# A change to a kernel

A Trainium2 kernel in raw Bass. Each change is traced through the code before it is run; then its result is given, and at the end why.

## The inputs

From the reference program:

~~~python
kernel_name = 'mk_gnn_resnorm_d4_gnn_r8_47b7a5'
~~~

The reference program's inputs, by name, type and shape:

~~~text
x: float32 [12500, 64]
src: int32 [412500]
dst: int32 [412500]
edge_attr_32: float32 [412500, 32]
edge_type_64: int32 [412500]
edge_weight1: float32 [412500, 1]
L0_gnn_basis: float32 [64, 64, 64]
L0_gnn_comp: float32 [64, 64]
L0_gnn_bias: float32 [64]
L0_gnn_res_w: float32 [64, 64]
L0_gnn_res_b: float32 [64]
L0_gnn_gamma: float32 [64]
L0_gnn_beta: float32 [64]
L1_gnn_W1: float32 [64, 128]
L1_gnn_b1: float32 [128]
L1_gnn_W2: float32 [128, 64]
L1_gnn_b2: float32 [64]
L2_gnn_mW1: float32 [160, 128]
L2_gnn_mb1: float32 [128]
L2_gnn_mW2: float32 [128, 64]
L2_gnn_mb2: float32 [64]
L2_gnn_uW1: float32 [128, 128]
L2_gnn_ub1: float32 [128]
L2_gnn_uW2: float32 [128, 64]
L2_gnn_ub2: float32 [64]
~~~

## The kernel

This version passes the check below. Parts that the changes do not touch are left out, as marked.

~~~python
import numpy as np
import concourse.bass as bass
from concourse import mybir
from contextlib import ExitStack
F32 = mybir.dt.float32
I32 = mybir.dt.int32
BF16 = mybir.dt.bfloat16
ALU = mybir.AluOpType
ACT = mybir.ActivationFunctionType
AX = mybir.AxisListType
N = 12500
E = 412500
P = 128
NT = 98
# ... lines 15 to 18 left out
NB = 124
# ... lines 20 to 27 left out
D = 112
HC = 3 * NT
HD = NT // 2 * D
GB = [(0, 7), (7, 7), (14, 6), (20, 6)]
RS = 7 * (W * NT + NT + P)
PC_N = 7
GRP = [(g * 4, min(4, NT - g * 4)) for g in range((NT + 3) // 4)]
EPS = 1e-5
def build(nc, x, xT, meta, dstp, d0, wgt, efT, base, ident, iota, basis, compT, l0v, res_wT,
          W1, l1b1, W2, l1b2, mW1, mb1, mW2, mb2, uW1, ub1, uW2, ub2, out):
    ctx = ExitStack()
    with ctx:
        def sb(name, shape, dt=F32):
            return ctx.enter_context(nc.sbuf_tensor(name, shape, dt))
# ... lines 42 to 49 left out
        Aj = [dram(f"Aj{h}", (NB, P, HD), BF16) for h in range(2)]
# ... lines 51 to 56 left out
        Z = sb("Z", [P, NT * 65])
# ... lines 58 to 68 left out
        big = sb("big", [P, 4 * K * P])
        G = [big[:, j * K * P:(j + 1) * K * P] for j in range(2)]
        OH = [big[:, (j + 2) * K * P:(j + 3) * K * P] for j in range(2)]
# ... lines 72 to 75 left out
        PT_ = ctx.enter_context(nc.psum_tensor("ps", [P, 4096], F32))
        PS = [PT_[:, 512 * i:512 * (i + 1)] for i in range(8)]
        x3 = X[:, :].rearrange("p (t f) -> p t f", f=64)
        z65 = Z[:, :].rearrange("p (t f) -> p t f", f=65)
        z3 = z65[:, :, 0:64]
        B3 = [big[:, NT * 64 * q:NT * 64 * (q + 1)].rearrange("p (t f) -> p t f", f=64) for q in range(2)]
# ... lines 82 to 86 left out
        def phase(names, body):
# ... lines 88 to 94 left out
            DENSE.update({n: ctx.enter_context(nc.semaphore(n)) for n in names if n not in DENSE})
            with ExitStack() as s:
                body(DENSE, s.enter_context(nc.Block()), s)
        PASS, used = {}, []
        def edge_phase(body, *swdge):
            names = ["sa", "sb", "st", "sv", "su", "sn", "sz", "sl", "sq", "sr", "sx", "sw", "sk",
                     "m0", "m1", "acc", "ix", "pool", "rel", "oh", "mul", "pe",
                     "w", "f0", "f1", "pre", "ag", "hp", "tr", "oT", "hd", "zf", "io", "pw",
                     "pr", "vw", "gb", "cm", "av", "as0", "as1",
                     "b0", "b1", "b2", "b3", "b4", "b5", "b6", "fr", "s1", "s2", "s3", "s4", "s5", "ce", "ct"]
# ... lines 105 to 110 left out
            else:
                PASS.update({n: ctx.enter_context(nc.semaphore("p_" + n)) for n in names})
            with ExitStack() as s:
                own = {n: ctx.enter_context(nc.semaphore(f"p{len(used)}_{n}")) for n in ("sg", "sh", "sc") + swdge}
                used.append(own)
                body(PASS | own, s.enter_context(nc.Block()), s)
# ... lines 117 to 126 left out
        def setup(sm, block, s):
            bas = big[0:64, 0:8192].rearrange("b (i o) -> b o i", o=64)
            cT = OH[1][0:64, 0:64]
            @block.sync
            def _(e):
                for h in range(2):
                    e.dma_start(big[0:64, 4096 * h:4096 * (h + 1)], basis).then_inc(sm["w"], 16)
# ... lines 134 to 161 left out
        def ytab(sm, block, s):
            def loc(name, shape, dt=F32):
                return s.enter_context(nc.sbuf_tensor(name, shape, dt))
# ... lines 165 to 171 left out
            Wt = [big[:, c * 512:(c + 1) * 512].rearrange("p (r o) -> p r o", o=8) for c in range(8)]
# ... lines 173 to 175 left out
            d0i, df = acc[:, 2 * NCH:3 * NCH + 1].bitcast(I32), Z[:, 0:NCH + 1]
# ... lines 177 to 206 left out
            def _(e):
# ... lines 208 to 210 left out
                outside = (lambda: nc.gpsimd.tensor_copy(da, di),
# ... lines 212 to 216 left out
                           lambda: nc.gpsimd.tensor_tensor(da, da, da, ALU.mult),
# ... lines 218 to 223 left out
                           lambda: nc.gpsimd.tensor_scalar(df, df, D - W + 0.5, None, ALU.is_gt),
# ... lines 225 to 303 left out
        def typed_pass(sm, block, s):
            table = Yd.rearrange("n (r o) -> (n r) o", o=64)
            def loc(name, shape, dt=F32):
                return s.enter_context(nc.sbuf_tensor(name, shape, dt))
            gv = [big[:, 1690 * j:1690 * (j + 1)].rearrange("p (k f) -> p k f", f=65) for j in range(2)]
            ohf = big[:, 3380:3380 + K * P]
            oh = ohf.rearrange("p (k n) -> p k n", n=P)
            aj = [Z[:, 0:NT * D // 2].bitcast(BF16), big[:, 6708:6708 + NT * D // 2].bitcast(BF16)]
            aw = [a.rearrange("p (c d) -> p c d", d=D) for a in aj]
# ... lines 313 to 325 left out
            def sync(e):
# ... lines 327 to 331 left out
                with e.Fori(0, NB // 2 - 1, 1) as i:
                    for j in range(2):
# ... lines 334 to 337 left out
                        for h in range(2):
                            e.dma_start(Aj[h][b], aj[j][:, HD * h:HD * (h + 1)]).then_inc(sm[f"as{j}"], 16)
                for j in range(2):
# ... lines 341 to 345 left out
                    for h in range(2):
                        e.dma_start(Aj[h][b], aj[j][:, HD * h:HD * (h + 1)]).then_inc(sm[f"as{j}"], 16)
# ... lines 348 to 360 left out
            def vector(e):
# ... lines 362 to 369 left out
                def prep(b, j, n):
                    e.wait_ge(sm[f"m{j}"], 32 * n)
                    nc.vector.scalar_tensor_tensor(out=ix[j][:, :], in0=mt[j][:, 0:K], scalar=float(NR),
                                                   in1=mt[j][:, K:2 * K], op0=ALU.mult, op1=ALU.add).then_inc(sm["ix"], 1)
# ... lines 374 to 382 left out
                    nc.vector.scalar_tensor_tensor(out=two(vw[j][:, :]), in0=two(vw[j][:, :]), scalar=float(NT),
                                                   in1=bc_t(cl[j][:, 0:K], 2, K), op0=ALU.mult,
# ... lines 385 to 396 left out
                    nc.vector.tensor_tensor(olo[r][:, 0:n, :], bc_t(iof[:, 0:P], n, P),
                                            bc_f(cl[j][:, K + k0:K + k0 + n], n, P), ALU.is_equal).then_inc(sm["gb"], 1)
                def add(b, j):
                    at = e.value_load(basei[0:1, bass.ds(b, 1)], min_val=0, max_val=N)
                    e.wait_ge(sm["pe"], b + 3)
                    e.wait_ge(sm["acc"], b + 2)
                    dst = acc[0:65, bass.ds(at, P)]
                    nc.vector.tensor_tensor(dst, dst, PS[j][0:65, 0:P], ALU.add).then_inc(sm["acc"], 1)
                def part(b, j, i, first):
                    e.wait_ge(sm["vw"], b + 1)
                    group(b, j, 0, first)
                    e.wait_ge(sm["av"], K * b + 2)
                    if not first:
                        e.wait_ge(sm["mul"], b)
                        e.wait_ge(sm["oh"], b)
                        e.wait_ge(sm["gb"], 4 * b)
                    prep(b + 1, 1 - j, i + 1 + j)
                    group(b, j, 1, first)
                    e.wait_ge(sm["pe"], b + 2)
                    nc.vector.tensor_tensor(oh, bc_t(iof[:, 0:P], K, P), bc_f(rl[j][:, 0:K], K, P),
                                            ALU.is_equal).then_inc(sm["oh"], 1)
                    group(b, j, 2, first)
                    if not first:
                        add(b - 1, 1 - j)
                    group(b, j, 3, first)
                    e.wait_ge(sm[f"g{j}"], 16 * K * i + 16 * K)
                    nc.vector.tensor_tensor(gv[j][:, :, 0:64], gv[j][:, :, 0:64], bc_f(pw[j], K, 64),
                                            ALU.mult).then_inc(sm["mul"], 1)
                e.sem_inc(sm["acc"], 2)
                e.wait_ge(sm["io"], W * NT // P + 3)
                prep(0, 0, 1)
                part(0, 0, 0, True)
                with e.Fori(0, NB // 2 - 1, 1) as i:
                    for j in (1, 0):
                        part(2 * i + 2 - j, j, i + 1 - j, False)
                part(NB - 1, 1, NB // 2 - 1, False)
                add(NB - 1, 1)
            def tensor(e):
                e.sem_inc(sm["pe"], 2)
                with e.Fori(0, NB // 2, 1) as i:
                    for j in range(2):
                        b = 2 * i + j
                        for g, (k0, n) in enumerate(GB):
                            e.wait_ge(sm["gb"], 4 * b + g + 1)
                            r = g % 2
                            for c in range(n):
                                k = k0 + c
                                q = 2 + 2 * (k % 2)
                                e.wait_ge(sm["av"], K * b + (k + 1))
                                nc.tensor.matmul(PS[q][:, 0:HC], olo[r][:, c, :], one[r][:, c, 0:HC], start=True, stop=False)
                                nc.tensor.matmul(PS[q + 1][:, 0:HC], olo[r][:, c, :], one[r][:, c, HC:2 * HC],
                                                 start=True, stop=True)
                                pr, pc = (r, c - 1) if c else (1 - r, GB[g - 1][1] - 1)
                                nc.tensor.matmul(PS[q][:, 0:NT], olo[pr][:, pc, :], oex[pr][:, pc, :],
                                                 start=False, stop=True).then_inc(sm["cm"], 1)
                        e.wait_ge(sm["mul"], b + 1)
                        e.wait_ge(sm["oh"], b + 1)
                        e.wait_ge(sm["acc"], b + 1)
                        for k in range(K):
                            last = nc.tensor.matmul(PS[j][0:65, 0:P], gv[j][:, k, :], oh[:, k, :],
                                                    start=(k == 0), stop=(k == K - 1))
                        last.then_inc(sm["pe"], 1)
            def scalar(e):
                e.sem_inc(sm["av"], 2)
                e.sem_inc(sm["as0"], 32)
                e.sem_inc(sm["as1"], 32)
                with e.Fori(0, NB // 2, 1) as i:
                    for j in range(2):
                        b = 2 * i + j
                        e.wait_ge(sm["vw"], b + 1)
                        e.wait_ge(sm[f"as{j}"], 32 * i + 32)
                        with e.Fori(0, K // 2, 1) as h:
                            for c in range(2):
                                at = e.value_load(rl[j][0:1, bass.ds(2 * h + (K + c), 1)], min_val=0, max_val=D - W)
                                e.wait_ge(sm["cm"], K * b + 2 * h + (c + 1))
                                e.wait_ge(sm["av"], K * b + 2 * h + (c + 2))
                                nc.scalar.activation(aw[j][:, :, bass.ds(at, W)].rearrange("p c (u d) -> p c u d", u=2),
                                                     cell[c], ACT.Copy).then_inc(sm["av"], 1)
            choose(sm, block, {"sync": sync, "gpsimd": gpsimd, "vector": vector, "tensor": tensor, "scalar": scalar},
                   general(sm, table, True, False))
# ... lines 477 to 497 stand in the diff
                    for c in range(PC_N + 2):
                        if c < PC_N:
                            nc.scalar.activation(wz[:, PC[c], 0:64], z3[:, PC[c], :], ACT.Copy).then_inc(sm["s1"], 1)
                        if 1 <= c <= PC_N:
                            e.wait_ge(sm["s2"], c)
                            nc.scalar.activation(wz[:, PC[c - 1], 64:128], z3[:, PC[c - 1], :], ACT.Copy).then_inc(sm["s3"], 1)
                        if c >= 2:
                            e.wait_ge(sm["s4"], c - 1)
                            nc.scalar.activation(wz[:, PC[c - 2], 128:192], z3[:, PC[c - 2], :],
                                                 ACT.Copy).then_inc(sm["s5"], 1)
# ... lines 508 to 513 stand in the diff
                    nc.vector.tensor_scalar(mk[:, :], mk[:, :], pcol[:, :], None, ALU.is_gt).then_inc(sm["ce"], 1)
                    for c in range(PC_N + 1):
                        if c < PC_N:
                            e.wait_ge(sm["s1"], c + 1)
                            nc.vector.tensor_tensor(z3[:, PC[c], :], z3[:, PC[c], :], wz[:, PC[c], 0:64],
                                                    ALU.subtract).then_inc(sm["s2"], 1)
                        if c:
                            e.wait_ge(sm["s3"], c)
                            nc.vector.tensor_tensor(z3[:, PC[c - 1], :], z3[:, PC[c - 1], :], wz[:, PC[c - 1], 64:128],
                                                    ALU.subtract).then_inc(sm["s4"], 1)
                    def add(b, j):
                        at = e.value_load(basei[0:1, bass.ds(b, 1)], min_val=0, max_val=N)
                        e.wait_ge(sm["tr"], b + 3)
                        e.wait_ge(sm["ct"], b + 2)
                        dst = acc[0:64, bass.ds(at, D)]
                        nc.vector.tensor_tensor(dst, dst, pt[j], ALU.add).then_inc(sm["ct"], 1)
                    def part(b, j, first):
                        if not first:
                            add(b - 1, 1 - j)
                        m = mk[0:D, bass.ds(b, 1)]
                        t = tt[j][0:D, :]
# ... lines 535 to 544 stand in the diff
                        part(2 * i + 1, 1, False)
                        part(2 * i + 2, 0, False)
                    part(NB - 1, 1, False)
                    add(NB - 1, 1)
                def tensor(e):
                    e.sem_inc(sm["tr"], 2)
                    e.sem_inc(sm["fr"], 3)
                    e.wait_ge(sm["s5"], PC_N)
                    e.sem_inc(sm["fr"], 1)
                    def turn(b, j):
                        e.wait_ge(sm["ce"], 3 * b + 9)
                        e.wait_ge(sm["ct"], b + 1)
                        nc.tensor.matmul(pt[j], tt[j][0:D, :], idt[0:D, 0:D], start=True, stop=True).then_inc(sm["tr"], 1)
                    def part(b, j, i, first):
                        e.wait_ge(sm["ce"], 3 * b + 3)
                        for h in range(2):
# ... lines 561 to 567 stand in the diff
                                turn(b - 1, 1 - j)
                    part(0, 0, 0, True)
                    with e.Fori(0, NB // 2 - 1, 1) as i:
                        part(2 * i + 1, 1, i, False)
                        part(2 * i + 2, 0, i + 1, False)
                    part(NB - 1, 1, NB // 2 - 1, False)
                    turn(NB - 1, 1)
                choose(sm, block, {"sync": sync, "vector": vector, "tensor": tensor, "scalar": scalar},
                       general(sm, table, False, False))
            return body
        def choose(sm, block, fast, slow):
            engines = {"sync": block.sync, "gpsimd": block.gpsimd, "vector": block.vector,
                       "tensor": block.tensor, "scalar": block.scalar}
            for name in engines:
                def run(e, name=name):
                    v = e.value_load(flagi[0:1, 0:1], min_val=0, max_val=NB * EB)
                    with e.If(v == 0):
                        if name in fast:
                            fast[name](e)
                    with e.Else():
                        if name in slow:
                            slow[name](e)
                engines[name](run)
        def general(sm, table, typed, wide):
            F = P if wide else 65 if typed else 64
            FG = P if wide else 64
            L = 11 if wide else 9
            msg, cur, Qg, new = (G[0][:, P * q:P * (q + 1)] for q in range(4))
            S, LT, dB, tmp = (G[1][:, P * q:P * (q + 1)] for q in range(4))
            dF, wS, cN, oF, efc, back = (G[1][:, 600:601], G[1][:, 601:602], G[1][:, 602:603], G[1][:, 603:604],
                                         G[1][0:32, 640:768], G[1][:, 768:896])
            mI, iS, iD, iO = (G[1][:, 610 + 4 * q:611 + 4 * q + 2 * (q == 0)].bitcast(I32) for q in range(4))
            zero = OH[0][:, 0:3168]
            def chunks(e, f):
                with e.Fori(0, NB, 1) as b:
                    with e.Fori(0, K, 1) as k:
                        f(b, k, b * K + k)
            def tiles(e, f):
                with e.Fori(0, NT, 1) as t:
                    f(t)
            def sync(e):
                e.wait_ge(sm["sz"], 1)
                for q in range(4):
                    e.dma_start(Ad.rearrange("(p a) f -> p (a f)", p=P)[:, 3168 * q:3168 * (q + 1)], zero).then_inc(sm["sw"], 16)
                if wide:
                    e.dma_start(wA[0:32, 0:128], mW1[128:160, :]).then_inc(sm["sw"], 16)
                else:
                    e.sem_inc(sm["sw"], 16)
                def f(b, k, c):
                    e.wait_ge(sm["sk"], c + 1)
                    e.dma_start(mI, meta[b][:, 0:3 * K].rearrange("p (s k) -> p s k", k=K)[:, :, bass.ds(k, 1)],
                                allow_slow_non_contiguous=True).then_inc(sm["sa"], 16)
                    e.dma_start(wS, wgt[b][:, bass.ds(k, 1)], allow_slow_non_contiguous=True).then_inc(sm["sa"], 16)
                    e.dma_start(efc, efT[b, bass.ds(k, 1)].rearrange("a f n -> (a f) n")).then_inc(sm["sa"], 16)
                chunks(e, f)
                e.wait_ge(sm["sk"], NB * K + 1)
                def g(t):
                    e.wait_ge(sm["sx"], t + 1)
                    e.dma_start(back, Ad[bass.ds(t * P, P), :]).then_inc(sm["sl"], 16)
                tiles(e, g)
                e.wait_ge(sm["sl"], NT * 16)
            def gpsimd(e):
                e.sem_inc(sm["sk"], 1)
                e.wait_ge(sm["sw"], 16 * 5)
                e.wait_ge(sm["sx"], 1)
                def f(b, k, c):
                    e.wait_ge(sm["sb"], c + 1)
                    e.sem_inc(sm["sq"], 1)
                    e.indirect_dma_start(msg[:, 0:FG], None, table,
                                         bass.IndirectOffsetOnAxis(ap=iS, axis=0)).then_inc(sm["sg"], 16)
                    e.indirect_dma_start(cur, None, Ad, bass.IndirectOffsetOnAxis(ap=iD, axis=0)).then_inc(sm["sh"], 16)
                    if wide:
                        e.indirect_dma_start(Qg, None, Qd, bass.IndirectOffsetOnAxis(ap=iD, axis=0)).then_inc(sm["si"], 16)
                    e.wait_ge(sm["sn"], c + 1)
                    e.sem_inc(sm["sq"], 1)
                    e.indirect_dma_start(Ad, bass.IndirectOffsetOnAxis(ap=iO, axis=0), new, None).then_inc(sm["sc"], 16)
                    e.wait_ge(sm["sc"], c * 16 + 16)
                    e.sem_inc(sm["sk"], 1)
                chunks(e, f)
            def tensor(e):
# ... lines 648 to 666 left out
            def vector(e):
# ... lines 668 to 674 left out
                def f(b, k, c):
# ... lines 676 to 681 left out
                    if typed:
                        nc.vector.scalar_tensor_tensor(out=iS, in0=mI[:, 0:1], scalar=float(NR), in1=mI[:, 1:2],
                                                       op0=ALU.mult, op1=ALU.add)
# ... lines 685 to 691 left out
                    link(nc.vector.tensor_tensor(tmp, S, LT, ALU.mult))
# ... lines 693 to 696 left out
                    link(nc.vector.tensor_tensor(oF, oF, cN, ALU.mult))
# ... lines 698 to 704 left out
                    elif typed:
                        nc.vector.tensor_scalar(msg[:, 0:64], msg[:, 0:64], wS, None, ALU.mult).then_inc(sm["sv"], 1)
# ... lines 707 to 716 left out
        PT = 14
        NPC = NT // PT
        PC = [slice(p * PT, (p + 1) * PT) for p in range(NPC)]
        ON_POOL = 2
        def ln_vector(e, link, sm, src, d, sq, pre=None):
            def step(p):
                if p < NPC:
# ... lines 724 to 727 left out
                    nc.vector.scalar_tensor_tensor(out=d[:, c, :], in0=bc_f(st1[:, c], PT), scalar=-1.0 / 64,
                                                   in1=src[:, c, :], op0=ALU.mult, op1=ALU.add).then_inc(sm["ld"], 1)
# ... lines 730 to 732 left out
                if p == NPC:
                    nc.vector.tensor_scalar(st2[:, :], st2[:, :], 1.0 / 64, EPS, ALU.mult, ALU.add).then_inc(sm["v"], 1)
# ... lines 735 to 741 left out
        def dense0(sm, block, s):
            xt = OH[0][:, 0:1536].rearrange("p (a n) -> p a n", a=3)
            tb = OH[1][:, 0:1536].rearrange("p (a n) -> p a n", a=6)
            PA, PR = (0, 1, 2), (3, 6, 7)
# ... lines 746 to 748 left out
            NG = len(GRP)
# ... lines 750 to 760 left out
            def _(e):
                nc.gpsimd.tensor_tensor(x3, x3, bc_t(vec(V_BET), NT, 64), ALU.add).then_inc(sm["xb"], 1)
                e.wait_ge(sm["dr"], 1)
                for p in range(NPC - ON_POOL, NPC):
                    nc.gpsimd.tensor_tensor(z3[:, PC[p], :], B3[1][:, PC[p], :], bc_f(dr[:, PC[p]], PT),
                                            ALU.mult).then_inc(sm["tp"], 1)
                for p in range(NPC):
                    last = nc.gpsimd.tensor_tensor(x3[:, PC[p], :], B3[1][:, PC[p], :], bc_f(st2[:, PC[p]], PT), ALU.mult)
                last.then_inc(sm["xb"], 1)
            @block.tensor
            def _(e):
                e.wait_ge(sm["w"], 32)
                e.wait_ge(sm["one"], 3)
                def stat(t0, n, src, bank, first, last):
                    full = n - 1 if t0 + n == NT else n
                    ins = nc.tensor.matmul(PS[bank][:, 0:full * 64], ones[:, :], src[:, t0:t0 + full, :],
                                           start=first, stop=last and full == n)
                    if full < n:
                        ins = nc.tensor.matmul(PS[bank][:, full * 64:n * 64], ones[0:LAST, :], src[0:LAST, NT - 1, :],
                                               start=first, stop=last)
                    return ins
                for g, (t0, n) in enumerate(GRP):
# ... lines 783 to 789 left out
                    for t in range(n):
                        last = nc.tensor.matmul(PS[PR[g % 3]][:, t * 64:t * 64 + 64], xt[:, g % 3, t * P:(t + 1) * P],
                                                wA[:, 0:64], start=True, stop=True)
                    last.then_inc(sm["pe"], 1)
# ... lines 794 to 796 left out
                for g in (NG - 2, NG - 1):
                    e.wait_ge(sm["y"], g + 1)
                    last = stat(*GRP[g], z3, 4, False, g == NG - 1)
                last.then_inc(sm["bn"], 1)
                for p in range(NPC):
                    e.wait_ge(sm["bq"], p + 1)
                    for h in range(2):
                        last = stat(p * PT + 7 * h, 7, sq3, 5, p + h == 0, p == NPC - 1 and h == 1)
                last.then_inc(sm["bn"], 1)
                to_acc(e, sm, 65)
            @block.vector
            def _(e):
# ... lines 809 to 826 left out
                link(nc.vector.tensor_scalar(bn[0], bn[0], 1.0 / N, None, ALU.mult))
# ... lines 828 to 834 left out
                nc.vector.tensor_scalar(bn[1], bn[1], 1.0 / N, EPS, ALU.mult, ALU.add).then_inc(sm["v"], 1)
                e.wait_ge(sm["r"], 1)
                link(nc.vector.reciprocal(bn[1], bn[1]))
                link(nc.vector.tensor_tensor(bn[1], bn[1], vec(V_GAM), ALU.mult))
                e.wait_ge(sm["xb"], 1)
                def pre(p):
                    c = PC[p]
                    link(nc.vector.tensor_tensor(z3[:, c, :], z3[:, c, :], bc_t(bn[1], PT, 64), ALU.mult))
# ... lines 843 to 848 left out
                nc.vector.tensor_tensor(dr, st2[:, :], dinv[:, :], ALU.mult).then_inc(sm["dr"], 1)
                e.wait_ge(sm["dr"], 1)
                nc.vector.tensor_copy(z65[:, :, 64:65], dg1.unsqueeze(2))
                for p in range(NPC - ON_POOL):
                    nc.vector.tensor_tensor(z3[:, PC[p], :], B3[1][:, PC[p], :], bc_f(dr[:, PC[p]], PT),
                                            ALU.mult).then_inc(sm["tv"], 1)
# ... lines 855 to 884 left out
        def to_acc(e, sm, F):
            for g, (t0, n) in enumerate(GRP):
# ... lines 887 to 889 left out
                for t in range(n):
                    last = nc.tensor.transpose(PS[6 + g % 2][0:F, t * P:(t + 1) * P], z65[:, t0 + t, 0:F], idt[:, :])
                last.then_inc(sm["at"], 1)
# ... lines 893 to 897 left out
        def dense1(sm, block, s):
            hT = [OH[1][:, 512 * q:512 * q + 512] for q in range(2)]
            d2 = OH[0][:, 0:NT]
            NG = len(GRP)
# ... lines 902 to 920 left out
            def _(e):
# ... lines 922 to 928 left out
                def second(g):
# ... lines 930 to 933 left out
                    for t in range(n):
                        last = nc.tensor.matmul(PS[2 + g % 2][:, t * 64:t * 64 + 64], hT[g % 2][:, t * P:(t + 1) * P],
                                                wB[:, 0:64], start=True, stop=True)
                    last.then_inc(sm["q"], 1)
                def third(g):
# ... lines 939 to 942 left out
                    for t in range(n):
                        last = nc.tensor.transpose(PS[4 + g % 2][0:64, t * P:(t + 1) * P], z3[:, t0 + t, :], idt[:, :])
                    last.then_inc(sm["t"], 1)
# ... lines 946 to 950 left out
            def _(e):
                link = chain(e, sm["a"])
                nc.vector.memset(wA[64:128, 0:128], 0.0).then_inc(sm["zw"], 1)
                link(nc.vector.tensor_tensor(d2, dinv[:, :], dinv[:, :], ALU.mult))
                for g, (t0, n) in enumerate(GRP):
                    e.wait_ge(sm["q"], g + 1)
                    r = PS[2 + g % 2][:, 0:n * 64].rearrange("p (t f) -> p t f", f=64)
                    nc.vector.tensor_tensor(z3[:, t0:t0 + n, :], r, bc_f(d2[:, t0:t0 + n], n, 64),
                                            ALU.mult).then_inc(sm["z"], 1)
# ... lines 960 to 972 left out
        def dense1b(sm, block, s):
            xT2 = [wB[:, :], wC[:, :]]
            pq = [G[0][:, 1024 * q:1024 * q + 1024].rearrange("p (t f) -> p t f", f=256) for q in range(3)]
            sq3 = big[:, 3200:3200 + NT * 64].rearrange("p (t f) -> p t f", f=64)
            NG = len(GRP)
# ... lines 978 to 994 left out
            def _(e):
                for g, (t0, n) in enumerate(GRP):
                    if g >= 2:
                        e.wait_ge(sm["ev"], g - 1)
                    for t in range(n):
                        last = nc.tensor.transpose(PS[g % 2][:, t * P:(t + 1) * P], acc[:, (t0 + t) * P:(t0 + t + 1) * P],
                                                   idt[:, :])
                    last.then_inc(sm["pe"], 1)
                e.wait_ge(sm["w"], 32)
                def tr(g):
# ... lines 1005 to 1008 left out
                    for t in range(n):
                        last = nc.tensor.transpose(PS[g % 2][0:64, t * P:(t + 1) * P], x3[:, t0 + t, :], idt[:, :])
                    last.then_inc(sm["xt"], 1)
                e.wait_ge(sm["zq"], 4)
                tr(0)
                for g, (t0, n) in enumerate(GRP):
# ... lines 1015 to 1020 left out
                    for h in range(2):
                        for t in range(n):
                            last = nc.tensor.matmul(PS[2 + 2 * h + g % 2][:, t * P:(t + 1) * P],
                                                    xT2[g % 2][:, t * P:(t + 1) * P],
                                                    wA[:, h * P:(h + 1) * P], start=True, stop=True)
                        last.then_inc(sm["pp"], 1)
            @block.vector
            def _(e):
# ... lines 1029 to 1031 left out
                for g, (t0, n) in enumerate(GRP):
                    e.wait_ge(sm["pe"], g + 1)
                    a = PS[g % 2][:, 0:n * P].rearrange("p (t f) -> p t f", f=P)[:, :, 0:64]
                    nc.vector.tensor_tensor(z3[:, t0:t0 + n, :], a, bc_f(dinv[:, t0:t0 + n], n, 64),
                                            ALU.mult).then_inc(sm["ev"], 1)
# ... lines 1037 to 1046 left out
                for p in range(NPC - ON_POOL):
                    nc.vector.tensor_tensor(x3[:, PC[p], :], z3[:, PC[p], :], bc_f(st2[:, PC[p]], PT),
                                            ALU.mult).then_inc(sm["tv"], 1)
# ... lines 1050 to 1057 left out
            def _(e):
# ... lines 1059 to 1061 left out
                for p in range(NPC - ON_POOL, NPC):
                    nc.gpsimd.tensor_tensor(x3[:, PC[p], :], z3[:, PC[p], :], bc_f(st2[:, PC[p]], PT),
                                            ALU.mult).then_inc(sm["tp"], 1)
# ... lines 1065 to 1085 left out
        def wide(sm, block, s):
            oh = [OH[j][:, :].rearrange("p (k n) -> p k n", n=P) for j in range(2)]
            gv = [G[j][:, :].rearrange("p (k n) -> p k n", n=P) for j in range(2)]
            ef = [s.enter_context(nc.sbuf_tensor(f"ef{j}", [P, K * P], F32)) for j in range(2)]
            qw = [s.enter_context(nc.sbuf_tensor(f"qw{j}", [P, P], F32)) for j in range(2)]
            hid = Z[:, 0:1536].rearrange("p (a n) -> p a n", a=3)
            oT = Z[:, 1536:2560].rearrange("p (a n) -> p a n", a=2)
            CH = [list(range(4 * q, min(4 * q + 4, K))) for q in range(NQ)]
            FW = 32
            def sync(e):
                e.wait_ge(sm["zf"], 3)
# ... lines 1097 to 1121 left out
            def vector(e):
                e.sem_inc(sm["acc"], 2)
                nc.vector.tensor_copy(PS[7][:, 0:P], io[:, :]).then_inc(sm["io"], 1)
                for v in (wA[:, 0:128], ef[0][:, :], ef[1][:, :]):
                    nc.vector.memset(v, 0.0).then_inc(sm["zf"], 1)
# ... lines 1127 to 1169 left out
            def tensor(e):
                e.wait_ge(sm["w"], 16)
                with e.Fori(0, NB // 2, 1) as i:
                    for j in range(2):
                        b = 2 * i + j
                        def tr(q):
                            for c, k in enumerate(CH[q]):
                                last = nc.tensor.transpose(PS[q % 2][:, c * P:(c + 1) * P], oh[j][:, k, :], idt[:, :])
                            last.then_inc(sm["tr"], 1)
                        def agg(q):
                            e.wait_ge(sm["hd"], NQ * b + q + 1)
                            for c, k in enumerate(CH[q]):
                                last = nc.tensor.matmul(PS[4 + j][:, 0:P], hid[:, q % 3, c * P:(c + 1) * P], oh[j][:, k, :],
                                                        start=(k == 0), stop=(k == K - 1))
                            last.then_inc(sm["ag"], 1)
# ... lines 1185 to 1189 left out
                        for q, ch in enumerate(CH):
                            e.wait_ge(sm["oT"], NQ * b + q + 1)
                            for c, k in enumerate(ch):
                                o = PS[2 + q % 2][:, c * P:(c + 1) * P]
                                nc.tensor.matmul(o, ef[j][:, k * P:(k + 1) * P], wA[:, 0:128], start=True, stop=False)
                                last = nc.tensor.matmul(o, oT[:, q % 2, c * P:(c + 1) * P], qw[j][:, :],
                                                        start=False, stop=True)
                            last.then_inc(sm["pre"], 1)
# ... lines 1198 to 1204 left out
        def dense2(sm, block, s):
# ... lines 1206 to 1213 left out
            NG = len(GRP)
# ... lines 1215 to 1225 left out
            def _(e):
                e.wait_ge(sm["w"], 64)
                def first(g):
# ... lines 1229 to 1231 left out
                    for t in range(n):
                        last = nc.tensor.matmul(PS[g % 2][:, t * 64:t * 64 + 64], acc[:, (t0 + t) * P:(t0 + t + 1) * P],
                                                mW, start=True, stop=True)
                    last.then_inc(sm["p1"], 1)
                def second(g):
# ... lines 1237 to 1240 left out
                    for t in range(n):
                        last = nc.tensor.transpose(PS[2 + g % 2][:, t * P:(t + 1) * P], cat[g % 2][:, t, :], idt[:, :])
                    last.then_inc(sm["p2"], 1)
# ... lines 1244 to 1250 left out
                def fourth(g):
# ... lines 1252 to 1255 left out
                    for t in range(n):
                        last = nc.tensor.matmul(PS[6 + g % 2][:, t * 64:t * 64 + 64], uh[g % 2][:, t * P:(t + 1) * P], u2,
                                                start=True, stop=True)
                    last.then_inc(sm["p4"], 1)
# ... lines 1260 to 1264 left out
            def _(e):
                for g, (t0, n) in enumerate(GRP):
# ... lines 1267 to 1269 left out
                    nc.gpsimd.tensor_tensor(c[:, 0:n, 64:128], bc_f(deg[:, t0:t0 + n], n, 64),
                                            bc_t(vec(V_MB2), n, 64), ALU.mult)
# ... lines 1272 to 1275 left out
                for p in range(NPC - ON_POOL, NPC):
                    nc.gpsimd.tensor_tensor(x3[:, PC[p], :], z3[:, PC[p], :], bc_f(st2[:, PC[p]], PT),
                                            ALU.mult).then_inc(sm["tp"], 1)
            @block.vector
            def _(e):
# ... lines 1281 to 1310 left out
                link(nc.vector.tensor_tensor(dr, st2[:, :], dg1, ALU.mult))
                link(nc.vector.tensor_tensor(st1[:, :], st1[:, :], dr, ALU.mult))
                link(nc.vector.tensor_tensor(st1[:, :], st1[:, :], dr, ALU.mult))
# ... lines 1314 to 1316 left out
                link(nc.vector.tensor_tensor(st2[:, :], st2[:, :], dr, ALU.mult))
                e.sem_inc(sm["dr"], 1)
                for p in range(NPC - ON_POOL):
                    nc.vector.tensor_tensor(x3[:, PC[p], :], z3[:, PC[p], :], bc_f(st2[:, PC[p]], PT),
                                            ALU.mult).then_inc(sm["tv"], 1)
# ... lines 1322 to 1417 left out
~~~

## The check

Each version is built for the chip and then run in the instruction-level simulator with its race detector on. The run must end, and the outputs must be finite and agree with the reference within bounds. A version can fail by a data race, a semaphore race, a deadlock, NaN or inf, wrong values, a read of memory that it has not written, or a refusal by the build. The simulator fills memory that was never written with NaN and refuses most reads of bytes that still belong to an earlier tile. The race detector takes semaphore waits and drains, with what follows from them, as order. Queue order serves between TensorE's matmuls and transposes, except in the row-tile case below; on another engine it does not order a compute instruction's write after an earlier compute instruction's read, whatever the distance. It also counts as data races, when nothing orders them, two engines on one PSUM bank and 32-partition quadrant, reads included; two matmuls from different row tiles of one tiling mode into one bank and quadrant; and two Pool instructions in which different Q7 cores both read or both write the same 16 partitions, the cores being counted from each operand's start partition. A wait on an engine's compute instruction covers its earlier compute instructions. Most reads of SBUF or PSUM bytes last written under another tensor's name are refused, padding included.

## Change 1, to the kernel above

~~~diff
--- before.py
+++ after.py
@@ -477,21 +477,21 @@
         def conv(table, tag):
             def body(sm, block, s):
                 wz = big[:, 0:NT * 96].bitcast(BF16).rearrange("p (t f) -> p t f", f=192)
-                buf = [big[:, NT * 96:NT * 96 + HD // 2].bitcast(BF16),
-                       s.enter_context(nc.sbuf_tensor(f"cb{tag}0", [P, HD], BF16))[:, :],
-                       s.enter_context(nc.sbuf_tensor(f"cb{tag}1", [P, HD], BF16))[:, :],
-                       Z[:, 0:HD // 2].bitcast(BF16)]
-                cells = [v.rearrange("p (c d) -> p c d", d=D) for v in buf]
+                HB = HD + P - D
+                buf = [big[:, NT * 96:NT * 96 + HB // 2].bitcast(BF16),
+                       s.enter_context(nc.sbuf_tensor(f"cb{tag}0", [P, HB], BF16))[:, :],
+                       s.enter_context(nc.sbuf_tensor(f"cb{tag}1", [P, HB], BF16))[:, :],
+                       Z[:, 0:HB // 2].bitcast(BF16)]
                 tt = [s.enter_context(nc.sbuf_tensor(f"ct{tag}{j}", [P, 64], F32)) for j in range(2)]
                 mk = s.enter_context(nc.sbuf_tensor(f"cm{tag}", [P, NB], F32))
-                pa = [PS[j][0:D, 0:192] for j in range(2)]
+                pa = [PS[j][:, 0:192] for j in range(2)]
                 pt = [PS[2 + j][0:64, 0:D] for j in range(2)]
                 def load(e, h):
                     with e.Fori(0, NB // 2, 1) as i:
                         for j in range(2):
                             u = 2 * j + h
                             e.wait_ge(sm["fr"], 4 * i + (u + 1))
-                            e.dma_start(buf[u], Aj[h][2 * i + j]).then_inc(sm[f"b{u}"], 16)
+                            e.dma_start(buf[u][:, 0:HD], Aj[h][2 * i + j]).then_inc(sm[f"b{u}"], 16)
                 def sync(e):
                     load(e, 0)
                 def scalar(e):
@@ -508,6 +508,8 @@
                     load(e, 1)
                 def vector(e):
                     e.sem_inc(sm["ce"], 5)
+                    for u in (1, 2):
+                        nc.vector.memset(buf[u][:, HD:HB], 0.0)
                     e.sem_inc(sm["ct"], 1)
                     nc.vector.tensor_tensor(mk[:, :], basef[:, 1:NB + 1], basef[:, 0:NB], ALU.subtract).then_inc(sm["ct"], 1)
                     e.wait_ge(sm["ct"], 2)
@@ -535,10 +537,10 @@
                         e.wait_ge(sm["tr"], b + 1)
                         e.wait_ge(sm["fr"], 2 * b + 6)
                         e.wait_ge(sm["ce"], 3 * b + 6)
-                        nc.vector.tensor_scalar(t, pa[j][:, 0:64], m, None, ALU.mult).then_inc(sm["ce"], 1)
+                        nc.vector.tensor_scalar(t, pa[j][0:D, 0:64], m, None, ALU.mult).then_inc(sm["ce"], 1)
                         for q in (1, 2):
                             e.wait_ge(sm["ce"], 3 * b + (6 + q))
-                            nc.vector.scalar_tensor_tensor(out=t, in0=pa[j][:, 64 * q:64 * q + 64], scalar=m, in1=t,
+                            nc.vector.scalar_tensor_tensor(out=t, in0=pa[j][0:D, 64 * q:64 * q + 64], scalar=m, in1=t,
                                                            op0=ALU.mult, op1=ALU.add).then_inc(sm["ce"], 1)
                     part(0, 0, True)
                     with e.Fori(0, NB // 2 - 1, 1) as i:
@@ -561,7 +563,7 @@
                             e.wait_ge(sm[f"b{2 * j + h}"], 16 * i + 16)
                             for c in range(NT // 2):
                                 t = NT // 2 * h + c
-                                last = nc.tensor.matmul(pa[j], cells[2 * j + h][:, c, :], wz[:, t, :],
+                                last = nc.tensor.matmul(pa[j], buf[2 * j + h][:, D * c:D * c + P], wz[:, t, :],
                                                         start=(t == 0), stop=(t == NT - 1))
                             last.then_inc(sm["fr"], 1)
                             if h == 0 and not first:
~~~

### Trace

1. The diff, in order.
 - `HB = HD + P - D`: HD = 49·112 = 5488, so HB = 5504 bf16. All four `buf` views grow by 16 bf16: `big`, `cb…0`, `cb…1`, `Z`. `cells` goes.
 - `pa[j]` becomes `PS[j][:, 0:192]`, 128 partitions of banks 0 and 1 instead of 112.
 - `load` writes only `buf[u][:, 0:HD]`; semaphores b0 to b3 are unchanged.
 - `vector` gets two memsets, on columns 5488:5504 of u = 1 and u = 2, with no increment.
 - The VectorE reads of PSUM become `pa[j][0:D, …]`.
 - The stationary operand becomes `buf[2*j+h][:, D*c:D*c+P]`, 128 columns.

2. Bounds. GB sums to 26 and `gv` uses 1690 = 26·65, so K = 26 and `big` has 4·26·128 = 13312 fp32 columns. `wz` takes columns 0:9408. buf[0] takes 9408:12160, inside `big`. buf[3] takes Z[0:2752] of 6370. The two local tensors grow by 32 bytes each per partition, to 11008 bytes. That growth is small and the total cannot be formed from the printed lines. No bound is exceeded.

3. Matmul shapes. For c = 0 the columns are 0:128, for c = 24 they are 2688:2816, and for c = 48 they are 5376:5504. The last ends exactly at HB. K = 128 partitions, M = 128 and N = 192 fp32 (768 bytes in one bank). Both operands are bf16 and start on even bytes. Output row m depends only on stationary column m, so rows 0 to 111 still hold the old product. Rows 112 to 127 receive the first 16 columns of the next cell, or the tail when c = 48. The operands are legal.

4. Are the extra PSUM rows a bank hazard? Rows 96 to 111 already put the accesses in the fourth quadrant, so the bank × quadrant set is unchanged. VectorE reads rows 0 to 111 after `e.wait_ge(sm["fr"], 2 * b + 6)`. With 3 + 1 initial counts, b = 0 asks for 6, which means both halves are done. For b = 61 it asks for 128 = 4 + 2·62. PE rewrites bank j for b = 2 only after `ce >= 9`. With 5 initial plus 1 for the mask, that is 6 plus the three increments of b = 0. The reads are therefore finished first. `start=(t == 0)` covers all 128 rows. Closed.

5. Are the new memsets ordered before PE reads the tails? `e.sem_inc(sm["ce"], 5)` precedes them, so `ce >= 3` alone proves nothing. PE first executes `e.wait_ge(sm["s5"], PC_N)`, however. Each s5 increment follows ScalarE's `e.wait_ge(sm["s4"], c - 1)`, and s4 is raised by VectorE instructions issued after the memsets. A wait on an engine's compute instruction covers its earlier compute instructions, so the chain is memset, s4, s5, PE. The DMA writes 0:5488 and the memset 5488:5504, which are disjoint. Zero stays in those tails for every b. No race there.

6. Who writes the tail of buf[3]? It is Z fp32 columns 2744:2752. Since 42·65 = 2730, these are tile 42, features 14 to 21, inside `z3`. The last writer is VectorE's second subtraction (`s4`), with PC covering all 98 tiles, and ScalarE reads it before s5 completes. PE waits s5, and the name is Z. The residual after two bf16 parts are removed has few significant bits left, so the low 16 bits of each word should be zero or nearly so. The high halves are ordinary finite bf16 numbers. As bf16 this tail is finite.

7. Who writes the tail of buf[0]? It is `big` fp32 columns 9408 + 2744 = 12152 to 12160. `wz` stops at 9408 and the load stops at 12152, and the new memset loop is `for u in (1, 2)`, which omits u = 0. Nothing in conv writes it. Earlier phases do. `aj[1]` covers 6708:12196, and `B3[1]` covers 6272:12544. In dense0, `B3[1]` is read for every PC piece by the Pool multiply into x3, so it holds fp32 data. Column 12152 is 12152 − 6272 = 5880 = 91·64 + 56, that is tile 91, features 56 to 63. These bytes are written, under the name `big`, so neither a never-written nor a foreign-name read occurs.

8. What do those bytes mean as bf16? dense0's `xt` ends at 6656 + 1536 = 8192, and `tb` covers 9984:11520. dense1's `hT` covers 9984:11008. None reaches 12152, so the fp32 centred values of `B3[1]` stay there if dense0 runs before conv, as its `to_acc` tail suggests; the phase calls are left out. Each fp32 word is read as two bf16. The high half is finite. The low half is bits 15:0 of a rounded fp32 value, effectively arbitrary. Its exponent field is bits 14:7, all ones in one of 256 patterns, and that is inf or NaN. There are 128 partitions × 8 words = 1024 low halves. About four are non-finite, and the chance of none is near exp(−4) = 2 percent.

9. Where do they go? At b = 0, h = 0, c = 48, `buf[0][:, 5376:5504]` enters the array with these values in stationary columns 112 to 127. The product with `wz[:, 48, :]` puts inf or NaN in several of PS[0] rows 112 to 127 across the 192 columns, and later matmuls of the group keep it. Even-numbered b repeats this. Do they reach an output? `pa[j][0:D, …]` reads only rows 0 to 111, and `tt[j][0:D, :]` likewise. The final values are not touched. The fault is non-finite data on the way, in a matmul's operand and in its PSUM output.

10. Remaining places. The loads wait on `fr` for the PE reads of the same buffer, and the tail is not reloaded. buf[3] loads need fr ≥ 4, reached only after s5. Next phases overwrite `big` and `Z` after the Block, as before. Semaphore counts are unchanged, because the memsets add none, so no deadlock arises.

11. Weighing. Ordering, bounds, PSUM banks and the used rows all close. The one open place is the tail of buf[0]. It is stale fp32 reinterpreted as bf16, almost surely including inf or NaN patterns, and it is fed to TensorE in the first b. If intermediate values are checked for finiteness, this stops at the first group in bank 0. If only outputs are checked, the rows are never read and the version passes. The printed check names NaN or inf without saying where they are looked for, so the forecast leans moderately to a non-finite value on the way.

Verdict before the run: it produces NaN or inf (chance of passing: 45 in 100).

### Result

The version produced NaN or inf.

~~~text
NonfiniteError: big has 3 nan elements, 0.018310546875%
~~~

## Trying a fix

Steps 7 to 9 found it. The percentage gives 3 / 0.00018310546875 = 16384 elements, which is the 128 × 128 stationary slice of `big` at c = 48. Its 3 NaNs fit the tail `buf[0][:, HD:HB]`, which `for u in (1, 2)` leaves out.

~~~diff
--- before.py
+++ after.py
@@ -509,5 +509,5 @@
                 def vector(e):
                     e.sem_inc(sm["ce"], 5)
-                    for u in (1, 2):
+                    for u in (0, 1, 2):
                         nc.vector.memset(buf[u][:, HD:HB], 0.0)
                     e.sem_inc(sm["ct"], 1)
~~~

The added memset zeroes `big` columns 12152 to 12160, disjoint from `wz` and from each load, and s4 and s5 order it before the matmuls. No count or space changes. The tail of `buf[3]` stays: it holds residuals in `Z` left by two bf16 subtractions, whose low halves should be zero, so finite. A stray bit pattern there, hidden until now, is the remaining risk and looks small. Chance of passing: 88 in 100.

The patched version passed the check.

The run confirms that zeroing the tail of `buf[0]` removes the NaNs. It also passed with the tail of `buf[3]` left as residuals of `z3`, which shows them harmless for these inputs and not for all. It does not show which earlier phase left the old bytes, and the patched version was not run on a chip. The patch cures the fault and gives up no part of the change.

## Why change 1 failed

The deciding rule comes from the message: non-finite elements in a matmul operand fail the run, even if no output uses them. Before the change, `cells[2 * j + h][:, c, :]` took 112 columns that the load had filled, so no stationary slice reached past `HD`.

On a chip, the code sends stationary columns 112 to 127 only to PSUM rows 112 to 127, while VectorE reads `pa[j][0:D, …]`. The result would be unharmed, so only the checker objects (not run).

The trace in hindsight. Steps 7 to 9 decided it, and they hold: the uncovered tail of buf[0], the fp32 low halves read as bf16, and the c = 48 slice that takes them in. The result settles the doubt of step 11 on where finiteness is tested: an operand in `big` counts, not just an output. Step 8 rested on left-out phase calls for the claim that `B3[1]` data remains, which the message makes likely without naming the writer. Step 6 judged the tail of buf[3] finite. The failing run did not test that, and the patched version passed with that tail untouched.

To carry over. When a matmul operand is widened past the loaded columns, check for every buffer in the rotation who writes the extra columns and in which dtype, since stale fp32 read as bf16 can be NaN and the check rejects it even where the resulting PSUM rows are unused.
